# A change to a kernel

A Trainium2 kernel in Tile for eight cores. Each change is traced through the code before it is run; then its result is given, and at the end why.

## The inputs

From the reference program:

~~~python
kernel_name = 'mk_decoder_preln_d1_seqx_r8_3f6fa4'
~~~

The reference program's inputs, by name, type and shape, before any split over the cores:

~~~text
x: bfloat16 [16, 256, 128]
ctx_1024: bfloat16 [16, 64, 128]
L0_attn_Wq: bfloat16 [128, 128]
L0_attn_Wk: bfloat16 [128, 128]
L0_attn_Wv: bfloat16 [128, 128]
L0_attn_Wo: bfloat16 [128, 128]
L0_attn_gamma: bfloat16 [128]
L0_attn_beta: bfloat16 [128]
L0_xattn_Wk: bfloat16 [128, 128]
L0_xattn_Wv: bfloat16 [128, 128]
L0_xattn_bv: bfloat16 [128]
L0_xattn_Wq: bfloat16 [128, 128]
L0_xattn_bq: bfloat16 [128]
L0_xattn_Wo: bfloat16 [128, 128]
L0_xattn_bo: bfloat16 [128]
L0_ffn_Wr: bfloat16 [128, 8]
L0_ffn_br: bfloat16 [8]
L0_ffn_W1: bfloat16 [8, 128, 512]
L0_ffn_b1: bfloat16 [8, 512]
L0_ffn_W2: bfloat16 [8, 512, 128]
L0_ffn_b2: bfloat16 [8, 128]
~~~

## The kernel

This version passes the check below.

~~~python
import math
from contextlib import nullcontext
from concourse import mybir
from concourse.masks import make_identity
BF = mybir.dt.bfloat16
I32 = mybir.dt.int32
HIGH = 1e25
F32 = mybir.dt.float32
ALU = mybir.AluOpType
ACT = mybir.ActivationFunctionType
AX = mybir.AxisListType
_C8 = ("core_a", "core_b", "hbm")
def input_shard_spec():
    return {"x": (_C8, None, None), "ctx_1024": (_C8, None, None)}
def kernel(tc, ins, outs):
    nc = tc.nc
    out = outs[0]
    from contextlib import ExitStack
    with ExitStack() as es:
        const = es.enter_context(tc.sbuf_pool(name="const", bufs=1))
        work = es.enter_context(tc.sbuf_pool(name="work", bufs=2))
        hp = es.enter_context(tc.sbuf_pool(name="hp", bufs=6))
        psb = es.enter_context(tc.psum_pool(name="psb", bufs=2))
        psa = es.enter_context(tc.psum_pool(name="psa", bufs=2))
        psm = es.enter_context(tc.psum_pool(name="psm", bufs=1))
        alt = es.enter_context(tc.sbuf_pool(name="alt", bufs=2))
        chk = const.tile([128, 2, 34, 1], F32, name="chk")
        turn = [0]
        def mmb(b):
            def alloc(shape, dt=F32):
                return psm.tile(shape, dt, name="mm%d" % b, tag="mm%d" % b, bufs=1)
            return alloc
        def mm(shape, dt=F32):
            turn[0] ^= 1
            return mmb(turn[0])(shape, dt)
        def acc(shape, dt=F32):
            return psa.tile(shape, dt, name="acc", tag="acc")
        def vcopy(o, i):
            nc.vector.tensor_copy(o, i)
        def acopy(o, i):
            nc.scalar.copy(o, i)
        zt = const.tile([128, 128], BF, name="zt")
        nc.vector.memset(zt[:], 0.0)
        ident = const.tile([128, 128], BF, name="ident")
        make_identity(nc, ident[:])
        ones = const.tile([1, 128], BF, name="ones")
        nc.vector.memset(ones[:], 1.0)
        eps = const.tile([128, 1], F32, name="eps")
        nc.vector.memset(eps[:], 1e-5)
        vxs = [const.tile([128, 2, 16, 9], BF, name="vx%d" % b) for b in range(2)]
        vx1one = vxs[1][:, 0, 0, 8:9]
        xn3 = const.tile([128, 4, 128], BF, name="xn3")
        for b in range(2):
            nc.vector.memset(vxs[b][:, :, :, 8:9], 1.0)
        nc.vector.memset(xn3[:, :, 0:1], 1.0)
        vo = const.tile([128, 2, 129], BF, name="vo")
        nc.gpsimd.memset(vo[:], 0.0)
        for b in range(2):
            nc.gpsimd.memset(vo[64 * b : 64 * b + 64, b, 128:129], 1.0)
        with tc.block(schedule_with_timeline_sim=True):
            x_sb = const.tile([128, 4, 128], BF, name="x_sb")
            for g in range(2):
                nc.sync.dma_start(out=x_sb[:, 2 * g : 2 * g + 2, :], in_=ins["x"][:, 128 * g : 128 * g + 128, :].rearrange("b q d -> q b d"))
            wraw = {}
            def load_w(k, eng):
                wt = const.tile([128, 128], BF, name="raw_" + k)
                eng.dma_start(out=wt[:], in_=ins["L0_" + k][:, :])
                wraw[k] = wt
            load_w("attn_Wk", nc.scalar)
            load_w("attn_Wq", nc.sync)
            load_w("attn_Wv", nc.scalar)
            load_w("xattn_Wv", nc.scalar)
            nc.scalar.preload_act_table_set("natural_log_exp_and_others")
            ctx_sb = const.tile([128, 128], BF, name="ctx_sb")
            nc.sync.dma_start(out=ctx_sb[:], in_=ins["ctx_1024"].rearrange("b s d -> (b s) d"))
            load_w("xattn_Wk", nc.sync)
            load_w("xattn_Wq", nc.sync)
            load_w("attn_Wo", nc.sync)
            load_w("xattn_Wo", nc.sync)
            def colvec(k):
                t = const.tile([128, 1], BF, name="c_" + k)
                nc.gpsimd.dma_start(out=t[:], in_=ins["L0_" + k].rearrange("(p o) -> p o", o=1))
                return t
            gam = colvec("attn_gamma")
            bet = colvec("attn_beta")
            bq = colvec("xattn_bq")
            bv = colvec("xattn_bv")
            bo = const.tile([1, 128], BF, name="bo")
            nc.gpsimd.dma_start(out=bo[:], in_=ins["L0_xattn_bo"].rearrange("(o p) -> o p", o=1))
            w1 = const.tile([128, 8, 512], BF, name="w1")
            w1r = const.tile([128, 8, 512], BF, name="w1r")
            w2 = const.tile([128, 8, 4, 128], BF, name="w2")
            wr = const.tile([128, 8], BF, name="wr")
            wrr = const.tile([128, 8], BF, name="wrr")
            b2 = const.tile([8, 128], BF, name="b2")
            nc.sync.dma_start(out=wr[:], in_=ins["L0_ffn_Wr"][:, :])
            nc.sync.dma_start(out=wrr[:], in_=ins["L0_ffn_Wr"][0:1, :].to_broadcast([128, 8]))
            nc.sync.dma_start(out=b2[:], in_=ins["L0_ffn_b2"][:, :])
            for h in range(2):
                s = slice(4 * h, 4 * h + 4)
                nc.sync.dma_start(out=w1[:, s, :], in_=ins["L0_ffn_W1"][s].rearrange("e d f -> d e f"))
                nc.sync.dma_start(
                    out=w1r[:, s, :], in_=ins["L0_ffn_W1"][s, 0:1].rearrange("e d f -> d e f").to_broadcast([128, 4, 512])
                )
                nc.sync.dma_start(out=w2[:, s, :, :], in_=ins["L0_ffn_W2"][s].rearrange("e (p k) d -> p e k d", k=4))
            hm = const.tile([128, 4], F32, name="hm")
            nc.vector.tensor_reduce(hm[:], ident[:].rearrange("p (g j w) -> p j g w", g=4, j=4), axis=AX.XY, op=ALU.add)
            kdiv = const.tile([128, 8], F32, name="kdiv")
            for k in range(8):
                nc.gpsimd.memset(kdiv[:, k : k + 1], 1.0 / (k + 1))
            mhalf = const.tile([128, 2], F32, name="mhalf")
            nc.gpsimd.memset(mhalf[:], -0.5)
            smask = const.tile([128, 32], F32, name="smask")
            nc.gpsimd.memset(smask[:], 1.0)
            nc.gpsimd.memset(smask[:, 0::8], 0.0)
            tri = const.tile([128, 128], BF, name="tri")
            nc.gpsimd.memset(tri[:], 1.0)
            nc.gpsimd.affine_select(
                out=tri[:], in_=tri[:], pattern=[[1, 128]], compare_op=ALU.is_ge, fill=0.0, base=0, channel_multiplier=-1
            )
            perm = const.tile([128, 2, 2, 128], BF, name="perm")
            nc.gpsimd.memset(perm[:], 0.0)
            for j in range(2):
                for h in range(2):
                    nc.gpsimd.tensor_copy(perm[:, j, h, 64 * h : 64 * h + 64], ident[:, j::2])
            cmat = const.tile([128, 128], BF, name="cmat")
            nc.vector.tensor_scalar(cmat[:], ident[:], -1.0 / 128.0, None, op0=ALU.add)
            betb = const.tile([128, 128], BF, name="betb")
            nc.gpsimd.tensor_copy(betb[:], bet[:].to_broadcast([128, 128]))
            def big2w(shape, dt):
                return psb.tile(shape, dt, name="big", tag="big")
            def transposed(src, pool=mm):
                p = pool([128, 128], BF)
                nc.tensor.transpose(p[:], src, ident[:])
                return p
            def wT(k, perm=False, ev=vcopy, pool=mm):
                p = transposed(wraw[k][:], pool)
                t = const.tile([128, 128], BF, name="T_" + k)
                if perm:
                    ev(t[:].rearrange("p (h d) -> p h d", h=16), p[:].rearrange("p (d h) -> p h d", h=16))
                else:
                    ev(t[:], p[:])
                return t
            def stats(src, name, pool):
                st = work.tile([128, 2, 6], F32, name="st_" + name)
                mv = work.tile([128, 2, 2], F32, name="mv_" + name)
                rs = work.tile([128, 2], F32, name="rs_" + name)
                for i in range(2):
                    nc.vector.bn_stats(st[:, i, :], src(i))
                    nc.vector.bn_aggr(mv[:, i, :], st[:, i, :])
                if not pool:
                    nc.scalar.activation(rs[:], mv[:, :, 1], ACT.Ln, bias=eps[:])
                    nc.scalar.activation(rs[:], rs[:], ACT.Exp, scale=-0.5)
                else:
                    ve = work.tile([128, 2], F32, name="ve_" + name)
                    nc.vector.tensor_scalar(ve[:], mv[:, :, 1], 1e-5, None, op0=ALU.add)
                    nc.gpsimd.tensor_tensor(rs[:], ve[:], mhalf[:], op=ALU.pow)
                return mv, rs
            def apply_ln(dst, src, mv, rs, i):
                nc.vector.tensor_scalar(dst, src, mv[:, i, 0:1], rs[:, i : i + 1], op0=ALU.subtract, op1=ALU.mult)
            def to_T(srcs, name, mm, ev=vcopy):
                dst = work.tile([128, 256], BF, name="T_" + name)
                p = mm([128, 256], BF)
                for i in range(2):
                    nc.tensor.transpose(p[:, i * 128 : (i + 1) * 128], srcs(i), ident[:])
                ev(dst[:], p[:])
                return dst
            W = {}
            roots = {}
            kTs, qms, vlast = {}, {}, {}
            def ln1(b):
                xn1 = work.tile([128, 2, 128], BF, name="xn1")
                mv, rs = stats(lambda i: x_sb[:, 2 * b + i, :], "x1", False)
                for i in range(2):
                    apply_ln(xn1[:, i, :], x_sb[:, 2 * b + i, :], mv, rs, i)
                return to_T(lambda i: xn1[:, i, :], "x1", mm)
            def qkv_proj(g, xT):
                kT = work.tile([128, 2, 128], BF, name="kT")
                qm = work.tile([128, 4, 256], BF, name="qm")
                qb = work.tile([128, 256], BF, name="qb")
                pk = mm([128, 256])
                nc.tensor.matmul(pk[:], lhsT=W["kT"][:], rhs=xT[:], start=True, stop=True)
                pq = mm([128, 256])
                nc.tensor.matmul(pq[:], lhsT=W["qT"][:], rhs=xT[:], start=True, stop=True)
                vcopy(kT[:].rearrange("p b t -> p (b t)"), pk[:])
                if g == 0:
                    for j in range(2):
                        nc.scalar.activation(qm[:, j, :], pq[:], ACT.Copy, scale=hm[:, j : j + 1])
                qev = nc.vector.tensor_copy(qb[:], pq[:])
                for j in range(2 if g == 0 else 0, 4):
                    qev = nc.vector.tensor_scalar(qm[:, j, :], qb[:], hm[:, j : j + 1], None, op0=ALU.mult)
                pv = acc([128, 2, 128])
                for b in range(2):
                    nc.tensor.matmul(pv[:, b, :], lhsT=xT[:, b * 128 : (b + 1) * 128], rhs=W["vT"][:], start=True, stop=True)
                with tc.issue_after(qev.ins):
                    vlast[g] = nc.vector.tensor_copy(vxs[g][:, :, :, 0:8], pv[:].rearrange("p t (h d) -> p t h d", d=8))
                kTs[g], qms[g] = kT, qm
            def attn(g, hooks=(), safe=False):
                pv = acc([128, 2, 16, 9])
                hooks = list(hooks)
                scs = {}
                if g == 0:
                    steps = [
                        [[(4 * (2 * w + v) + j, b, 0) for b in range(2) for j in js] for v in range(2)] for js in ((0,), (1,), (2, 3)) for w in range(2)
                    ]
                else:
                    steps = [
                        [[(4 * (2 * w + v) + j, b, s) for s in (1, 0) for j in (jj, jj + 1)] for v in range(2)]
                        for jj in (0, 2) for w in range(2) for b in range(2)
                    ]
                def scores(n):
                    sc = psb.tile([128, 2, 4, 128], F32, name="big", tag="big")
                    w = len(steps[n][0])
                    at = 0
                    while at < w:
                        h, b, s = steps[n][0][at]
                        m = 2 if at + 1 < w and steps[n][0][at + 1][1:] == (b, s) else 1
                        for u in range(2):
                            h = steps[n][u][at][0]
                            r = slice(32 * (h // 4), 32 * (h // 4) + 32)
                            nc.tensor.matmul(
                                sc[:, u, at : at + m, :], lhsT=kTs[s][r, b, :],
                                rhs=qms[g][r, h % 4 : h % 4 + m, b * 128 : (b + 1) * 128], start=True, stop=True,
                            )
                        at += m
                    scs[n] = sc
                def pv_of(n, pt):
                    for u in range(2):
                        for at, (h, b, s) in enumerate(steps[n][u]):
                            if s == g:
                                nc.tensor.matmul(pv[:, b, h, :], lhsT=pt[:, u, at, :], rhs=vxs[g][:, b, h, :], start=True, stop=(g == 0))
                                if g == 1:
                                    nc.tensor.matmul(pv[:, b, h, :], lhsT=pt[:, u, at + 2, :], rhs=vxs[0][:, b, h, :], start=False, stop=True)
                def probs(pt, n):
                    for u in range(2):
                        for at, (h, b, s) in enumerate(steps[n][u]):
                            if s != g:
                                continue
                            r = slice(32 * (h // 4), 32 * (h // 4) + 32)
                            p = mm([128, 2, 128])
                            for s2 in range(g + 1):
                                nc.tensor.matmul(
                                    p[:, s2, :], lhsT=qms[g][r, h % 4, b * 128 : (b + 1) * 128], rhs=kTs[s2][r, b, :], start=True, stop=True
                                )
                            z = alt.tile([128, 2, 128], F32, name="z")
                            if g == 1:
                                vcopy(z[:, 0, :], p[:, 0, :])
                            nc.vector.tensor_tensor(z[:, g, :], p[:, g, :], hide[:], op=ALU.add)
                            zf = z[:, 0 : g + 1, :].rearrange("p s t -> p (s t)")
                            top = alt.tile([128, 1], F32, name="top")
                            nc.vector.tensor_reduce(top[:], zf, axis=AX.X, op=ALU.max)
                            nc.vector.tensor_scalar(zf, zf, top[:], None, op0=ALU.subtract)
                            pr = alt.tile([128, 2, 128], BF, name="pr")
                            nc.scalar.activation(pr[:, 0 : g + 1, :], z[:, 0 : g + 1, :], ACT.Exp, scale=1.0 / math.sqrt(8.0))
                            for s2 in range(g + 1):
                                vcopy(pt[:, u, at + (2 if s2 < g else 0), :], transposed(pr[:, s2, :])[:])
                if not safe:
                    scores(0)
                    scores(1)
                for n in range(len(steps)):
                    pt = hp.tile([128, 2, 4, 128], BF, name="pt", tag="pt", bufs=8)
                    w = len(steps[n][0])
                    if safe:
                        probs(pt, n)
                        pv_of(n, pt)
                        continue
                    nc.scalar.activation(pt[:, :, 0:w], scs.pop(n)[:, :, 0:w], ACT.Exp, scale=1.0 / math.sqrt(8.0))
                    for u in range(2):
                        nd = w if g == 0 else 2
                        dg = pt[:, u, 0:nd]
                        if g == 0 and u == 1:
                            nc.vector.tensor_tensor(dg, dg, tri[:].unsqueeze(1).to_broadcast([128, nd, 128]), op=ALU.mult)
                        else:
                            nc.gpsimd.affine_select(
                                out=dg, in_=dg, pattern=[[0, nd], [1, 128]], compare_op=ALU.is_ge,
                                fill=0.0, base=0, channel_multiplier=-1,
                            )
                    if hooks:
                        hooks.pop(0)()
                    if n + 2 < len(steps):
                        scores(n + 2)
                    pv_of(n, pt)
                assert not hooks
                rsum = chk[:, g, 0:32, :].rearrange("p (i h) o -> p i h o", i=2)
                if safe:
                    rsum = alt.tile([128, 2, 16, 1], F32, name="rsum")[:]
                qkv = work.tile([128, 2, 128], BF, name="qkv")
                nc.vector.reciprocal(rsum, pv[:, :, :, 8:9])
                nc.vector.tensor_tensor(
                    qkv[:].rearrange("p i (h d) -> p i h d", d=8), pv[:, :, :, 0:8], rsum.to_broadcast([128, 2, 16, 8]), op=ALU.mult
                )
                return qkv
            sc2 = 1.0 / math.sqrt(128.0)
            def chain(b, qkv, safe=False):
                mm = mmb(b)
                qT = to_T(lambda i: qkv[:, i, :], "q", mm)
                mv, rs = stats(lambda i: qkv[:, i, :], "q", b == 0)
                x2 = work.tile([128, 2, 128], F32, name="x2")
                p = mm([128, 2, 128])
                for i in range(2):
                    nc.tensor.matmul(p[:, i, :], lhsT=qT[:, i * 128 : (i + 1) * 128], rhs=W["wc"][:], start=True, stop=True)
                for i in range(2):
                    nc.vector.scalar_tensor_tensor(
                        x2[:, i, :], p[:, i, :], rs[:, i : i + 1], W["xb"][:, 2 * b + i, :], op0=ALU.mult, op1=ALU.add
                    )
                mv, rs = stats(lambda i: x2[:, i, :], "x2", pool=True)
                xn2 = work.tile([128, 2, 128], BF, name="xn2")
                for i in range(2):
                    apply_ln(xn2[:, i, :], x2[:, i, :], mv, rs, i)
                xn2T = to_T(lambda i: xn2[:, i, :], "x2", mm)
                px = work.tile([128, 128], BF, name="px")
                p = mm([128, 128])
                if safe:
                    for i in range(2):
                        r = slice(64 * i, 64 * i + 64)
                        nc.tensor.matmul(p[:, r], lhsT=xn2T[:, i * 128 : (i + 1) * 128], rhs=W["A"][:, r], start=True, stop=False)
                        nc.tensor.matmul(p[:, r], lhsT=bqb[:], rhs=kpT[:, r], start=False, stop=True)
                    z = alt.tile([128, 2, 64], F32, name="zx")
                    top = alt.tile([128, 2], F32, name="topx")
                    nc.vector.tensor_reduce(top[:], p[:].rearrange("p (b s) -> p b s", b=2), axis=AX.X, op=ALU.max)
                    for i in range(2):
                        nc.vector.tensor_scalar(z[:, i, :], p[:, 64 * i : 64 * i + 64], top[:, i : i + 1], None, op0=ALU.subtract)
                    pr = alt.tile([128, 128], BF, name="prx")
                    nc.scalar.activation(pr[:], z[:].rearrange("p b s -> p (b s)"), ACT.Exp, scale=sc2)
                    vcopy(px[:], transposed(pr[:], mm)[:])
                else:
                    for i in range(2):
                        r = slice(64 * i, 64 * i + 64)
                        nc.tensor.matmul(p[r, :], lhsT=W["A"][:, r], rhs=xn2T[:, i * 128 : (i + 1) * 128], start=True, stop=True)
                    nc.scalar.activation(px[:], p[:], ACT.Exp, scale=sc2, bias=W["cb"][:])
                x3 = work.tile([128, 2, 128], F32, name="x3")
                pv = mm([128, 2, 129])
                nc.tensor.matmul(pv[:], lhsT=px[:], rhs=vo[:], start=True, stop=True)
                rx = alt.tile([128, 2, 1], F32, name="rx")[:] if safe else chk[:, b, 32:34, :]
                nc.vector.reciprocal(rx, pv[:, :, 128:129])
                for i in range(2):
                    nc.vector.scalar_tensor_tensor(x3[:, i, :], pv[:, i, 0:128], rx[:, i, :], x2[:, i, :], op0=ALU.mult, op1=ALU.add)
                mv, rs = stats(lambda i: x3[:, i, :], "x3", b == 1)
                for i in range(2):
                    nc.vector.tensor_scalar(
                        xn3[:, 2 * b + i, 1:128], x3[:, i, 1:128], mv[:, i, 0:1], rs[:, i : i + 1], op0=ALU.subtract, op1=ALU.mult
                    )
                xn3T = to_T(lambda i: xn3[:, 2 * b + i, :], "x3", mm)
                return x3, xn3T
            def gates(b, xn3T):
                mm = mmb(b)
                pr = mm([128, 2, 8])
                for i in range(2):
                    nc.tensor.matmul(pr[:, i, :], lhsT=xn3T[:, i * 128 : (i + 1) * 128], rhs=wr[:], start=True, stop=True)
                sh = [128, 2, 8]
                v = nc.vector
                zs = work.tile(sh, F32, name="zs")
                for i in range(2):
                    v.max(zs[:, i, :], pr[:, i, :])
                cz = work.tile([128, 2, 2, 8], F32, name="cz")
                cs = work.tile([128, 2, 2, 8], F32, name="cs")
                zo = work.tile(sh, F32, name="zo")
                top = zs[:, :, 0:1].to_broadcast(sh)
                v.tensor_tensor(cz[:, 0], zs[:], top, op=ALU.subtract)
                v.tensor_tensor(cz[:, 1], cz[:, 0], cz[:, 0], op=ALU.mult)
                v.tensor_tensor(zo[:], pr[:], top, op=ALU.subtract)
                v.tensor_tensor_scan(
                    cs[:].rearrange("p q i k -> p (q i k)"), smask[:], cz[:].rearrange("p q i k -> p (q i k)"), 0.0, op0=ALU.mult, op1=ALU.add
                )
                kd = kdiv[:].rearrange("p (o k) -> p o k", o=1).to_broadcast(sh)
                mean = work.tile(sh, F32, name="mean")
                dk = work.tile(sh, F32, name="dk")
                dl = work.tile(sh, F32, name="dl")
                v.tensor_tensor(mean[:], cs[:, 0], kd, op=ALU.mult)
                v.scalar_tensor_tensor(dk[:], cs[:, 1], -4.0, kd, op0=ALU.add, op1=ALU.mult)
                v.tensor_tensor(dl[:], mean[:], mean[:], op=ALU.mult)
                v.tensor_tensor(dl[:], dl[:], dk[:], op=ALU.subtract)
                v.tensor_scalar(dl[:], dl[:], 1e-18, None, op0=ALU.max)
                nc.scalar.activation(dl[:], dl[:], ACT.Ln)
                roots[b] = nc.scalar.activation(dl[:], dl[:], ACT.Exp, scale=0.5)
                off = work.tile(sh, F32, name="off")
                sup = work.tile(sh, F32, name="sup")
                ts = work.tile([128, 2, 1], F32, name="ts")
                v.tensor_tensor(off[:], mean[:], cz[:, 0], op=ALU.subtract)
                v.tensor_scalar(mean[:], mean[:], 4.0, None, op0=ALU.add)
                v.tensor_tensor(sup[:], dl[:], off[:], op=ALU.is_ge)
                v.tensor_tensor(mean[:], mean[:], dl[:], op=ALU.subtract)
                v.tensor_tensor(sup[:], sup[:], mean[:], op=ALU.mult)
                v.tensor_reduce(ts[:, :, 0], sup[:], axis=AX.X, op=ALU.max)
                v.scalar_tensor_tensor(zo[:], zo[:], 4.0, ts[:].to_broadcast(sh), op0=ALU.add, op1=ALU.subtract)
                for i in range(2):
                    v.scalar_tensor_tensor(zo[:, i], zo[:, i], 0.0, zo[:, i], op0=ALU.max, op1=ALU.mult, accum_out=ts[:, i])
                gb = work.tile(sh, BF, name="gb")
                g = gb if b == 0 else work.tile(sh, F32, name="g")
                v.scalar_tensor_tensor(sup[:], ts[:].to_broadcast(sh), 1e-9, zo[:], op0=ALU.mult, op1=ALU.is_lt)
                v.reciprocal(ts[:], ts[:])
                for i in range(2):
                    v.scalar_tensor_tensor(gb[:, i], zo[:, i], ts[:, i], sup[:, i], op0=ALU.mult, op1=ALU.mult)
                if b == 1:
                    pg = mm([128, 2, 8])
                    for j in range(2):
                        for h in range(2):
                            nc.tensor.matmul(pg[:, j, :], lhsT=perm[:, j, h, :], rhs=gb[:, h, :], start=(h == 0), stop=(h == 1))
                    vcopy(g[:], pg[:])
                pg = mm([8, 256], BF)
                for i in range(2):
                    nc.tensor.transpose(pg[:, i * 128 : (i + 1) * 128], gb[:, i, :], ident[:])
                gT = work.tile([8, 256], BF, name="gT")
                vcopy(gT[:], pg[:])
                return g, gT
            def ffn(b, x3, xn3T, g, gT, safe=False):
                ob = work.tile([128, 258], BF, name="ob")
                obv = ob[:, 0:256].rearrange("p (i d) -> p i d", i=2)
                hts, ygs, st = {}, {}, {}
                def cols(i):
                    return slice(i * 128, (i + 1) * 128) if b == 0 else slice(i, 256, 2)
                if b == 1:
                    hi = work.tile([128, 2, 128], BF, name="hi")
                    lo = work.tile([128, 2, 128], BF, name="lo")
                    nc.gpsimd.tensor_copy(hi[:], x3[:])
                    nc.gpsimd.tensor_tensor(lo[:], x3[:], hi[:], op=ALU.subtract)
                def up(e):
                    ph = psb.tile([128, 4, 256], F32, name="big", tag="big")
                    for k in range(4):
                        nc.tensor.matmul(ph[:, k, :], lhsT=w1[:, e, k::4], rhs=xn3T[:], start=True, stop=True)
                    hts[e] = hp.tile([128, 4, 256], BF, name="ht", tag="ht", bufs=12)
                    with tc.issue_after(roots[b].ins) if e == 2 - b and not safe else nullcontext():
                        nc.scalar.activation(hts[e][:], ph[:], ACT.Relu)
                def begin():
                    p = st["p"]
                    for i in range(2):
                        if b == 1:
                            for h in range(2):
                                for part in (hi, lo):
                                    nc.tensor.matmul(
                                        p[:, i, :], lhsT=perm[:, i, h, :], rhs=part[:, h, :], start=False, stop=False
                                    )
                        nc.tensor.matmul(p[:, i, :], lhsT=gT[:, cols(i)], rhs=b2[:], start=False, stop=False)
                def gate(e):
                    ygs[e] = hp.tile([128, 2, 128], BF, name="yg", tag="yg", bufs=8)
                    nc.vector.tensor_tensor(ygs[e][:], st["y", e][:], g[:, :, e : e + 1].to_broadcast([128, 2, 128]), op=ALU.mult)
                def add(e, stop=False):
                    if e == 0:
                        st["p"] = mmb(b)([128, 2, 128])
                    nc.tensor.matmul(
                        st["p"][:].rearrange("p i d -> p (i d)"), lhsT=ident[:], rhs=ygs[e][:].rearrange("p i d -> p (i d)"),
                        start=(e == 0), stop=stop,
                    )
                    if e == 0:
                        begin()
                def down(e):
                    ht = hts.pop(e)
                    if e % 2 == 0 or e > last:
                        st["y"] = acc([128, 2, 2, 128])
                    yy = st["y", e] = st["y"][:, e % 2]
                    for i in range(2):
                        for k in range(4):
                            nc.tensor.matmul(yy[:, i, :], lhsT=ht[:, k, cols(i)], rhs=w2[:, e, k, :], start=(k == 0), stop=(k == 3))
                last = 7 - b
                up(0)
                up(1)
                for e in range(8):
                    if e + 2 < 8:
                        up(e + 2)
                    if e == 7 and b == 1:
                        add(6, True)
                        st["sum"] = work.tile([128, 2, 128], F32, name="sum6")
                        vcopy(st["sum"][:], st["p"][:])
                    down(e)
                    for n in () if e > last else (e - 1, e) if e % 2 == 1 else (e,) if e == last else ():
                        gate(n)
                    if e >= 3:
                        for n in {3: (0, 1), 4: (), 5: (2, 3), 6: (4, 5), 7: (6, 7)}[e]:
                            if n < 6 or b == 0:
                                add(n, n == last)
                    if b == 1 and e == 7:
                        for i in range(2):
                            nc.vector.scalar_tensor_tensor(
                                obv[:, i, :], st["y", 7][:, i, :], g[:, i, 7:8], st["sum"][:, i, :], op0=ALU.mult, op1=ALU.add
                            )
                    if b == 0 and e == 7:
                        nc.vector.tensor_tensor(obv, st["p"][:], x3[:], op=ALU.add)
                    yield ob
            W["kT"] = wT("attn_Wk", ev=acopy)
            W["qT"] = wT("attn_Wq", ev=acopy)
            xT0 = ln1(0)
            W["vT"] = wT("attn_Wv", perm=True)
            qkv_proj(0, xT0)
            xT1 = ln1(1)
            def big2():
                return psb.tile([128, 4, 128], BF, name="big", tag="big")
            wk2T = const.tile([128, 4, 128], BF, name="wk2T")
            p = big2()
            for n, src in enumerate([ctx_sb, wraw["xattn_Wk"], wraw["xattn_Wv"], wraw["xattn_Wo"]]):
                nc.tensor.transpose(p[:, n, :], src[:], ident[:])
            acopy(wk2T[:], p[:])
            ctxT, k2T, v2T, o2T = (wk2T[:, n, :] for n in range(4))
            woT_f = const.tile([128, 128], BF, name="woT_f")
            woT = const.tile([128, 128], BF, name="woT")
            p = transposed(wraw["attn_Wo"][:], big2w)
            acopy(woT_f[:], p[:])
            nc.vector.tensor_scalar(woT[:], p[:], gam[:], None, op0=ALU.mult)
            p = acc([128, 2, 128])
            nc.tensor.matmul(p[:, 0, :], lhsT=k2T, rhs=ctxT, start=True, stop=True)
            nc.tensor.matmul(p[:, 1, :], lhsT=v2T, rhs=ctxT, start=True, stop=True)
            kpT = const.tile([128, 128], BF, name="kpT")
            vT2 = const.tile([128, 128], BF, name="vT2")
            acopy(kpT[:], p[:, 0, :])
            nc.vector.tensor_scalar(vT2[:], p[:, 1, :], bv[:], None, op0=ALU.add)
            def prep_A():
                p = mm([128, 129])
                nc.tensor.matmul(p[:, 0:128], lhsT=wraw["xattn_Wq"][:], rhs=kpT[:], start=True, stop=True)
                nc.tensor.matmul(p[:, 128:129], lhsT=kpT[:], rhs=bq[:], start=True, stop=True)
                W["A"] = const.tile([128, 128], BF, name="A")
                vcopy(W["A"][:], p[:, 0:128])
                W["cb"] = const.tile([128, 1], F32, name="cb")
                nc.vector.tensor_scalar(W["cb"][:], p[:, 128:129], sc2, None, op0=ALU.mult)
            def prep_o():
                p = mm([128, 2, 128])
                nc.tensor.matmul(p[:, 0, :], lhsT=cmat[:], rhs=woT[:], start=True, stop=True)
                nc.tensor.matmul(p[:, 1, :], lhsT=betb[:], rhs=woT_f[:], start=True, stop=True)
                W["wc"] = const.tile([128, 128], BF, name="wc")
                vcopy(W["wc"][:], p[:, 0, :])
                W["xb"] = const.tile([128, 4, 128], F32, name="xb")
                nc.vector.tensor_tensor(W["xb"][:], p[:, 1, :].unsqueeze(1).to_broadcast([128, 4, 128]), x_sb[:], op=ALU.add)
            def prep_vo():
                p = mm([128, 128])
                nc.tensor.matmul(p[:], lhsT=vT2[:], rhs=o2T, start=True, stop=False)
                nc.tensor.matmul(p[:], lhsT=ones[:], rhs=bo[:], start=False, stop=True)
                for b in range(2):
                    r = slice(64 * b, 64 * b + 64)
                    vlast["vo"] = nc.vector.tensor_copy(vo[r, b, 0:128], p[r, :])
            def fold_wr():
                with tc.issue_after(vlast[1].ins):
                    nc.vector.tensor_tensor(wr[:], wr[:], wrr[:], op=ALU.subtract)
                nc.sync.dma_start(out=wr[0:1], in_=ins["L0_ffn_br"].rearrange("(o p) -> o p", o=1))
            def fold_w1(h):
                s = slice(4 * h, 4 * h + 4)
                with tc.issue_after(vlast["vo"].ins):
                    for e in range(4 * h, 4 * h + 4):
                        nc.vector.tensor_tensor(w1[:, e, :], w1[:, e, :], w1r[:, e, :], op=ALU.subtract)
                nc.sync.dma_start(out=w1[0:1, s], in_=ins["L0_ffn_b1"][s].rearrange("(o e) f -> o e f", o=1))
            qkv0 = attn(0, [lambda: None, lambda: qkv_proj(1, xT1), lambda: None, prep_o, lambda: (prep_A(), prep_vo())])
            fold_wr()
            x3_0, xn3T_0 = chain(0, qkv0)
            gates0 = gates(0, xn3T_0)
            qkv1 = attn(1, [lambda: fold_w1(0), lambda: fold_w1(1)])
            x3_1, xn3T_1 = chain(1, qkv1)
            gates1 = gates(1, xn3T_1)
            idle = psb.tile([128, 128], F32, name="big", tag="big")
            for _ in range(64):
                nc.tensor.matmul(idle[:], lhsT=zt[:], rhs=zt[:], start=True, stop=True)
            for ob0 in ffn(0, x3_0, xn3T_0, *gates0):
                pass
            fine = work.tile([128, 68], BF, name="fine")
            flat = chk[:].rearrange("p g n o -> p (g n o)")
            low = work.tile([128, 68], F32, name="low")
            nc.gpsimd.tensor_scalar(low[:], flat, HIGH, None, op0=ALU.is_lt)
            nc.gpsimd.tensor_scalar(fine[:], flat, 1.0 / HIGH, None, op0=ALU.is_gt)
            nc.gpsimd.tensor_tensor(fine[:], fine[:], low[:], op=ALU.mult)
            nc.vector.tensor_reduce(ob0[:, 256:257], fine[:], axis=AX.X, op=ALU.min)
            nc.gpsimd.memset(ob0[:, 257:258], 1.0)
            steps1 = ffn(1, x3_1, xn3T_1, *gates1)
            for _ in range(3):
                next(steps1)
        everys = [const.tile([128, 8, w], BF, name="every%d" % w) for w in (258, 256)]
        whole = [[everys[0][:], everys[1][:]], [list(range(8))]]
        def exchange(obs, cc):
            for g, ob in obs:
                cc.remote_dma_broadcast_einops(
                    everys[g][:], ob[:, 0 : 258 - 2 * g], remote_sem=cc.sems[g], repeat="R p f -> S p R f"
                )
        def store(g, cc):
            cc.wait_inc(cc.sems[g], 16, acquire=[everys[g][:]])
            if g == 0:
                for i in range(2):
                    nc.sync.dma_start(out=out[i::2, 0:128, :].rearrange("r q d -> q r d"), in_=everys[0][:, :, 128 * i : 128 * i + 128])
            else:
                for i, eng in ((0, nc.sync), (1, nc.scalar)):
                    eng.dma_start(
                        out=out[i::2, 128:256, :].rearrange("r (q j) d -> q r (j d)", j=2), in_=everys[1][64 * i : 64 * i + 64]
                    )
        with tc.collective(replica_groups=whole[1], shared_outs=whole[0], sems=2) as cc:
            exchange([(0, ob0)], cc)
            with tc.block(schedule_with_timeline_sim=True):
                for ob1 in steps1:
                    pass
            store(0, cc)
            okp = work.tile([128, 1], BF, name="okp")
            nc.vector.tensor_reduce(okp[:], everys[0][:, :, 256], axis=AX.X, op=ALU.min)
            p = mmb(0)([1, 1])
            nc.tensor.matmul(p[:], lhsT=vx1one, rhs=okp[:], start=True, stop=True)
            flag = work.tile([1, 1], I32, name="flag")
            nc.vector.tensor_scalar(flag[:], p[:], 127.5, None, op0=ALU.is_lt)
            unsafe = nc.values_load(flag[0:1, 0:1], min_val=0, max_val=1)
            exchange([(1, ob1)], cc)
            store(1, cc)
        with tc.If(unsafe != 0, preferred_fallthrough_block=False):
            hide = const.tile([128, 128], F32, name="hide")
            nc.gpsimd.memset(hide[:], 0.0)
            nc.gpsimd.affine_select(
                out=hide[:], in_=hide[:], pattern=[[-1, 128]], compare_op=ALU.is_ge, fill=-1e30, base=0, channel_multiplier=1
            )
            bqb = const.tile([128, 128], BF, name="bqb")
            vcopy(bqb[:], bq[:].to_broadcast([128, 128]))
            work = alt
            obs = []
            for g in range(2):
                x3, xn3T = chain(g, attn(g, safe=True), safe=True)
                for ob in ffn(g, x3, xn3T, *gates(g, xn3T), safe=True):
                    pass
                nc.gpsimd.memset(ob[:, 256:258], 1.0)
                obs.append((g, ob))
            with tc.collective(replica_groups=whole[1], shared_outs=whole[0], sems=2) as cc:
                exchange(obs, cc)
                for g in range(2):
                    store(g, cc)
~~~

## The check

Each version is built for the chip and then run in the instruction-level simulator with its race detector on. The run must end, and the outputs must be finite and agree with the reference within bounds. A version can fail by a data race, a semaphore race, a deadlock, NaN or inf, wrong values, a read of memory that it has not written, or a refusal by the build. The simulator fills memory that was never written with NaN and refuses most reads of bytes that still belong to an earlier tile. Tile gives a tile its slot at its first write; tiles of one tag take their slots in the order in which the code first writes them, while other ready work may be reordered; a deadlock over slots is found when the kernel is built. The race detector takes semaphore waits and drains, with what follows from them, as order. Queue order serves between TensorE's matmuls and transposes, except in the row-tile case below; on another engine it does not order a compute instruction's write after an earlier compute instruction's read, whatever the distance. It also counts as data races, when nothing orders them, two engines on one PSUM bank and 32-partition quadrant, reads included; two matmuls from different row tiles of one tiling mode into one bank and quadrant; and two Pool instructions in which different Q7 cores both read or both write the same 16 partitions, the cores being counted from each operand's start partition. A wait on an engine's compute instruction covers its earlier compute instructions. Most reads of SBUF or PSUM bytes last written under another tensor's name are refused, padding included.

## Change 1, to the kernel above

~~~diff
--- before.py
+++ after.py
@@ -414,6 +414,15 @@
                     lo = work.tile([128, 2, 128], BF, name="lo")
                     nc.gpsimd.tensor_copy(hi[:], x3[:])
                     nc.gpsimd.tensor_tensor(lo[:], x3[:], hi[:], op=ALU.subtract)
+                    p = mmb(0)([128, 2, 128])
+                    for i in range(2):
+                        for h in range(2):
+                            for part in (hi, lo):
+                                nc.tensor.matmul(
+                                    p[:, i, :], lhsT=perm[:, i, h, :], rhs=part[:, h, :], start=(h == 0 and part is hi), stop=(h == 1 and part is lo)
+                                )
+                    st["sum"] = hp.tile([128, 2, 128], F32, name="sum", tag="sum", bufs=5)
+                    vcopy(st["sum"][:], p[:])
                 def up(e):
                     ph = psb.tile([128, 4, 256], F32, name="big", tag="big")
                     for k in range(4):
@@ -421,60 +430,56 @@
                     hts[e] = hp.tile([128, 4, 256], BF, name="ht", tag="ht", bufs=12)
                     with tc.issue_after(roots[b].ins) if e == 2 - b and not safe else nullcontext():
                         nc.scalar.activation(hts[e][:], ph[:], ACT.Relu)
-                def begin():
-                    p = st["p"]
+                def bias(start):
                     for i in range(2):
-                        if b == 1:
-                            for h in range(2):
-                                for part in (hi, lo):
-                                    nc.tensor.matmul(
-                                        p[:, i, :], lhsT=perm[:, i, h, :], rhs=part[:, h, :], start=False, stop=False
-                                    )
-                        nc.tensor.matmul(p[:, i, :], lhsT=gT[:, cols(i)], rhs=b2[:], start=False, stop=False)
+                        nc.tensor.matmul(st["p"][:, i, :], lhsT=gT[:, cols(i)], rhs=b2[:], start=start, stop=start)
                 def gate(e):
-                    ygs[e] = hp.tile([128, 2, 128], BF, name="yg", tag="yg", bufs=8)
-                    nc.vector.tensor_tensor(ygs[e][:], st["y", e][:], g[:, :, e : e + 1].to_broadcast([128, 2, 128]), op=ALU.mult)
-                def add(e, stop=False):
+                    if b == 0:
+                        ygs[e] = hp.tile([128, 2, 128], BF, name="yg", tag="yg", bufs=8)
+                        nc.vector.tensor_tensor(ygs[e][:], st["y", e][:], g[:, :, e : e + 1].to_broadcast([128, 2, 128]), op=ALU.mult)
+                        return
+                    o = obv if e == 7 else hp.tile([128, 2, 128], F32, name="sum", tag="sum", bufs=5)
+                    for i in range(2):
+                        nc.vector.scalar_tensor_tensor(
+                            o[:, i, :], st["y", e][:, i, :], g[:, i, e : e + 1], st["sum"][:, i, :], op0=ALU.mult, op1=ALU.add
+                        )
+                    st["sum"] = o
+                def add(e):
                     if e == 0:
                         st["p"] = mmb(b)([128, 2, 128])
                     nc.tensor.matmul(
                         st["p"][:].rearrange("p i d -> p (i d)"), lhsT=ident[:], rhs=ygs[e][:].rearrange("p i d -> p (i d)"),
-                        start=(e == 0), stop=stop,
+                        start=(e == 0), stop=(e == 7),
                     )
                     if e == 0:
-                        begin()
+                        bias(False)
                 def down(e):
                     ht = hts.pop(e)
-                    if e % 2 == 0 or e > last:
+                    if e % 2 == 0 or b == 1 and e == 7:
                         st["y"] = acc([128, 2, 2, 128])
                     yy = st["y", e] = st["y"][:, e % 2]
                     for i in range(2):
                         for k in range(4):
                             nc.tensor.matmul(yy[:, i, :], lhsT=ht[:, k, cols(i)], rhs=w2[:, e, k, :], start=(k == 0), stop=(k == 3))
-                last = 7 - b
                 up(0)
                 up(1)
                 for e in range(8):
                     if e + 2 < 8:
                         up(e + 2)
-                    if e == 7 and b == 1:
-                        add(6, True)
-                        st["sum"] = work.tile([128, 2, 128], F32, name="sum6")
-                        vcopy(st["sum"][:], st["p"][:])
                     down(e)
-                    for n in () if e > last else (e - 1, e) if e % 2 == 1 else (e,) if e == last else ():
+                    for n in (e - 1, e) if e % 2 == 1 and (b == 0 or e < 7) else (e,) if b == 1 and e >= 6 else ():
                         gate(n)
-                    if e >= 3:
-                        for n in {3: (0, 1), 4: (), 5: (2, 3), 6: (4, 5), 7: (6, 7)}[e]:
-                            if n < 6 or b == 0:
-                                add(n, n == last)
-                    if b == 1 and e == 7:
-                        for i in range(2):
-                            nc.vector.scalar_tensor_tensor(
-                                obv[:, i, :], st["y", 7][:, i, :], g[:, i, 7:8], st["sum"][:, i, :], op0=ALU.mult, op1=ALU.add
-                            )
-                    if b == 0 and e == 7:
-                        nc.vector.tensor_tensor(obv, st["p"][:], x3[:], op=ALU.add)
+                    if b == 0:
+                        for n in {3: (0, 1), 5: (2, 3), 6: (4, 5), 7: (6, 7)}.get(e, ()):
+                            add(n)
+                        if e == 7:
+                            nc.vector.tensor_tensor(obv, st["p"][:], x3[:], op=ALU.add)
+                    elif e == 3:
+                        st["p"] = mmb(b)([128, 2, 128])
+                        bias(True)
+                        o = hp.tile([128, 2, 128], F32, name="sum", tag="sum", bufs=5)
+                        nc.vector.tensor_tensor(o[:], st["p"][:], st["sum"][:], op=ALU.add)
+                        st["sum"] = o
                     yield ob
             W["kT"] = wT("attn_Wk", ev=acopy)
             W["qT"] = wT("attn_Wq", ev=acopy)
~~~

### Trace

Step 1. The hunks in order.
- Hunk 1, at the head of `ffn` when `b == 1`: a tile `mmb(0)([128, 2, 128])` (PSUM tag mm0, bufs 1), eight matmuls of `perm` with `hi`/`lo`, and a copy into a new F32 tile, tag "sum", bufs 5, pool `hp`.
- Hunk 2: `begin` becomes `bias(start)`, which keeps only the b2 matmuls. `gate` splits: b == 0 as before, b == 1 a running `scalar_tensor_tensor` over "sum" tiles. `add` loses its `stop` argument and closes at e == 7. `down` restates when a new `acc` tile is taken. `last` and "sum6" go. The loop tail is rewritten, and b == 1 takes its mm1 tile at e == 3.

Step 2. Are all names still defined? `last` was read in `down`, in the gate list and in the add list, and all three are rewritten. `begin()` had one caller, now `bias(False)`. `add` takes one argument, and its only call is `add(n)`. `hi`, `lo` and `obv` are set before use. `o` is local to `gate` and, separately, to the loop. Nothing dangles.

Step 3. The gate list for b = 1, by hand, from `(e - 1, e) if e % 2 == 1 and (b == 0 or e < 7) else (e,) if b == 1 and e >= 6 else ()`: e=0 gives (); e=1 gives (0,1); e=2 (); e=3 (2,3); e=4 (); e=5 (4,5); e=6 (6); e=7 (7). Each expert comes once. For b = 0: (0,1), (2,3), (4,5), (6,7) at odd e. Adds at 3, 5, 6 and 7 follow their gates: adds (4,5) at e=6 use gates made at e=5, and adds (6,7) at e=7 use gates made just above. `stop=(e == 7)` equals the old stop for b = 0, whose `last` was 7.

Step 4. The acc tiles. `if e % 2 == 0 or b == 1 and e == 7` parses as even, or (b == 1 and e == 7). For b = 1, new tiles come at 0, 2, 4, 6 and 7. For e=6 the slice is [:,0]; for e=7 it is [:,1] of a fresh tile. The two acc slots alternate: the tile of e=4 needs the readers of tile 0 (gates 0 and 1, e=1). The tile of e=6 needs gates 2 and 3, and that of e=7 needs gates 4 and 5. Every one of those gates is traced earlier and waits for no later tile. The chain closes without a cycle.

Step 5. The accumulation bits of the new mm0 tile. For i=0: h=0 hi with start True, h=0 lo, h=1 hi, then h=1 lo with stop True. Then i=1 starts and clears the bits over the 2 KiB bank. The Trainium skill says that `first_mm` clears bits and not data, over the bank and the quadrants written. The group of i=0 is complete by then and gets no further addition, so its numbers stay. The tile is 2·128·4 = 1 KiB, inside one bank.

Step 6. The same for `bias(True)` on mm1: two single matmuls, start and stop True, disjoint columns, nothing added afterwards. For b = 0, `bias(False)` still follows the start matmul of `add(0)`, which covers all 256 columns, so the bias adds to set bits. Both bias matmuls have K=8 from partition 0, the same row tile, so no two row tiles meet there.

Step 7. Do rows still mean the same tokens? `perm[:, j, h, 64h:64h+64] = ident[:, j::2]`, so output row m = 64h+q of slice i takes x3 row 2q+i of half h. `cols(i)` for b = 1 is columns i, i+2, …, so column 2m+i = 128h+2q+i, the same token. The F32 `g` came through the same perm. All terms (residual, gated y, bias) sit in one layout, and `store` is untouched.

Step 8. The sum for b = 1: residual, gates 0 to 3, bias at e=3, gates 4 to 6, then gate 7 into `obv`. At e=3 the gate loop runs before the `elif e == 3`, and bias is added once. Bias here is sum g·b2 from `gT`, and no gate includes it. The total equals the old expression, with F32 partial sums where `ygs` rounded to bf16.

Step 9. Operands. `scalar_tensor_tensor(o[:, i, :], st["y", e][:, i, :], g[:, i, e : e + 1], st["sum"][:, i, :], ...)` has one tensor from PSUM, one from SBUF, and an F32 pointer scalar. `tensor_tensor(o[:], st["p"][:], st["sum"][:])` likewise has one PSUM input. The skill's limit of one PSUM tensor input on VectorE is kept. All operands start at partition 0, and no GpSimd instruction touches PSUM.

Step 10. The "sum" slots. Nine tiles in one `ffn(1)`: initial, gates 0 to 3, bias, gates 4, 5 and 6. With five slots, the sixth (bias) takes the slot of the initial tile, whose last reader is gate 0. The chain needs two live at once, so five cannot jam. Could a Vector write race with the earlier Vector read in the reused slot? The bias tile's input descends from gates 0 to 3 through read-after-write dependencies: the result of gate 0 is read by gate 1, and so on. The write therefore sits behind waits that cover gate 0. Each later reuse has the same chain.

Step 11. mm0 order. Before the new tile, mm0's user is `ffn(0)`'s p, whose last reader is `nc.vector.tensor_tensor(obv, st["p"][:], x3[:], op=ALU.add)`. The new tile is first written after that release, since code order rules the tag. Could `ffn(0)` need anything of `ffn(1)`? Its acc, big, yg and ht tiles all precede in code, so no. The later `p = mmb(0)([1, 1])` for the flag follows `vcopy(st["sum"][:], p[:])`, which sits in the first block. A PE write against the Vector read of this bank is ordered by the tile dependency.

Step 12. Blocks. `ffn(1)` pauses after e=2, with gates 0 and 1 done; the live sum tile crosses into the block inside the collective, as do `ob`, `hts` and the acc tile of e=2. Tile carries the accesses on those tiles. mm1 is taken at e=3 in the second block; its earlier user is `gates(1)`'s pg, copied out to `gT`. No conflict appears.

Step 13. The safe path. `work = alt` moves other tiles, while "sum" stays in `hp` with the same tag and shape. `mmb(0)` is free of `ffn(0)` there after its obv add. `gates` in this path returns `g` and `gT` in the same types.

Step 14. Space. "sum" adds 5 × 1 KiB; "sum6" leaves `work` and `alt`, 2 × 1 KiB each. The net is +1 KiB per partition. The large tiles (w1, w1r, w2 at 8 KiB each, pt 16 KiB, ht 24 KiB, everys about 8 KiB) leave the total far under 208 KiB.

Step 15. Weighing. No fault was found. The riskiest new access is the first use of mm0 by `ffn(1)` while `ffn(0)` finishes in that bank; it closes on the shared tag "mm0", bufs 1, with the obv add as the release. The forecast is that the build succeeds and the outputs agree.

Verdict before the run: it passes the check (chance of passing: 88 in 100).

### Result

The version passed the check.

## Why change 1 passed

A near version deadlocked:

~~~text
concourse.bass_interp.DeadlockException: Deadlock detected!
Tile sum_1137 (needed by I-1138, InstTensorScalarPtr from kernel.py::443) is waiting for a slot of tag 'sum' (without tag= or offset=, a tile's tag is its name) of pool 'hp' (bufs=2); all of that tag's slots are held by sum_1093, sum_1134.
Tile acc_1182 (needed by I-1183, InstMatmult from kernel.py::463) is waiting for a slot of tag 'acc' (without tag= or offset=, a tile's tag is its name) of pool 'psa' (bufs=2); all of that tag's slots are held by acc_1103, acc_1152.
If the tiles on a line above must be live at the same time, raise bufs= for their tag or give some of them another tag.
[cut]
~~~

From that version to this one:

~~~diff
--- before.py
+++ after.py
@@ -422,5 +422,5 @@
                                     p[:, i, :], lhsT=perm[:, i, h, :], rhs=part[:, h, :], start=(h == 0 and part is hi), stop=(h == 1 and part is lo)
                                 )
-                    st["sum"] = hp.tile([128, 2, 128], F32, name="sum", tag="sum", bufs=2)
+                    st["sum"] = hp.tile([128, 2, 128], F32, name="sum", tag="sum", bufs=5)
                     vcopy(st["sum"][:], p[:])
                 def up(e):
@@ -439,5 +439,5 @@
                         nc.vector.tensor_tensor(ygs[e][:], st["y", e][:], g[:, :, e : e + 1].to_broadcast([128, 2, 128]), op=ALU.mult)
                         return
-                    o = obv if e == 7 else hp.tile([128, 2, 128], F32, name="sum", tag="sum", bufs=2)
+                    o = obv if e == 7 else hp.tile([128, 2, 128], F32, name="sum", tag="sum", bufs=5)
                     for i in range(2):
                         nc.vector.scalar_tensor_tensor(
@@ -478,5 +478,5 @@
                         st["p"] = mmb(b)([128, 2, 128])
                         bias(True)
-                        o = hp.tile([128, 2, 128], F32, name="sum", tag="sum", bufs=2)
+                        o = hp.tile([128, 2, 128], F32, name="sum", tag="sum", bufs=5)
                         nc.vector.tensor_tensor(o[:], st["p"][:], st["sum"][:], op=ALU.add)
                         st["sum"] = o
~~~

The break that the near version shows is the slot count of tag "sum" where `ffn(1)` stops after three `next(steps1)` calls and resumes in the second `tc.block`. Initial, gate 0 and gate 1 results belong to the first block; gates 2 and 3, bias, and gates 4, 5 and 6 to the second. Gate 1's result is still unread at the boundary.

The near version differs only in `bufs=2`. Counting instruction ids along the code makes `sum_1093` likely gate 1's result, `sum_1134` gate 2's and `sum_1137` gate 3's, with `acc_1103`, `acc_1152` and `acc_1182` the tiles of e = 2, 4 and 6. Gate 3 reads `sum_1134`, so that slot cannot be free. Gate 1's tile has no reader after gate 2, yet the message still shows it holding a slot. Likely a tile carried into a block keeps its slot there; no printed line states this. The accumulator wait follows: gate 3 also reads `acc_1103`, and gates 4 and 5, which come after gate 3 in the chain, read `acc_1152`.

With `bufs=5`, that one held slot would leave four for a chain that needs two, and the build found a slot for gate 3. The deciding rule comes from the message: all slots of the tag were held. Three or four buffers: not run.

On a chip. No chip run of this version is shown, and a pass in the simulator leaves that open.

The trace in hindsight. The forecast was right, and step 10 was the deciding place, but its margin was wrong. "The chain needs two live at once, so five cannot jam" makes two slots enough; the near run jammed at two, with `sum_1093` held beyond the pair gate 3 needs, so three were wanted at that point. Five still covers it.

Step 12 listed "the live sum tile crosses into the block" and closed on "Tile carries the accesses", without asking whether its slot is freed there; that rested on unseen builder behaviour. Step 15 named the first use of mm0 as the riskiest access; the near run jammed at tag "sum" instead.

Recounts hold: nine sum tiles, the sixth being bias; each expert gated once; five acc tiles at 0, 2, 4, 6 and 7; space net +1 KiB. The pass settles the doubts on mm0, the mm1 tile and bank, and the bias layout in the simulator only.

To carry over. When a running sum becomes a chain of pool tiles in a generator that is paused between two blocks, count the slots with the tile carried over the boundary still held, besides the two that each link needs.
